# A change to a kernel

A Trainium2 kernel in Tile. Each change is traced through the code before it is run; then its result is given, and at the end why.

## The inputs

From the reference program:

~~~python
kernel_name = 'mk_decoder_preln_d1_seqx_r8_2d640b'
~~~

The reference program's inputs, by name, type and shape:

~~~text
x: float32 [8, 128, 512]
ctx_4096: float32 [8, 128, 512]
L0_attn_w_q: float32 [512, 4096]
L0_attn_w_k: float32 [512, 1024]
L0_attn_w_v: float32 [512, 1024]
L0_attn_w_o: float32 [4096, 512]
L0_ffn_gate_qweight: int32 [64, 1376]
L0_ffn_gate_scales: float16 [4, 1376]
L0_ffn_gate_zeros: int32 [4, 172]
L0_ffn_up_qweight: int32 [64, 1376]
L0_ffn_up_scales: float16 [4, 1376]
L0_ffn_up_zeros: int32 [4, 172]
L0_ffn_down_qweight: int32 [172, 512]
L0_ffn_down_scales: float16 [11, 512]
L0_ffn_down_zeros: int32 [11, 64]
~~~

## The kernel

This version passes the check below.

~~~python
from contextlib import ExitStack
import concourse.bass as bass
import concourse.tile as tile
from concourse import mybir
from concourse.masks import make_identity
from concourse._compat import with_exitstack
F32 = mybir.dt.float32
F32R = mybir.dt.float32r
F16 = mybir.dt.float16
BF16 = mybir.dt.bfloat16
I32 = mybir.dt.int32
I8 = mybir.dt.int8
AF = mybir.ActivationFunctionType
ALU = mybir.AluOpType
PSUM = bass.MemoryType.PSUM
P = 128
B = 8
H = 512
KT = 4
NG = 8
GH = 4
NH = 32
HB = 4
TH = 512
INTER = 1376
NFT = 11
EPS = 1e-5
SCALE = 128 ** -0.5
BIG = 3.0e38
NEG = -1.0e37
TINY = 1.0e-20
@with_exitstack
def tile_decoder(
    ctx: ExitStack,
    tc: tile.TileContext,
    x: bass.AP,
    cx: bass.AP,
    wq: bass.AP,
    wk: bass.AP,
    wv: bass.AP,
    wo: bass.AP,
    gq: bass.AP,
    gs: bass.AP,
    gz: bass.AP,
    uq: bass.AP,
    us: bass.AP,
    uz: bass.AP,
    dq: bass.AP,
    dsc: bass.AP,
    dz: bass.AP,
    out: bass.AP,
):
    nc = tc.nc
    def pool(name, bufs=1, **kw):
        return tc.alloc_tile_pool(name=name, bufs=bufs, **kw)
    const = pool("const")
    xres = pool("xres")
    small = pool("small", 4)
    nqp = pool("nq")
    ident = const.tile([P, P], F32, name="ident")
    make_identity(nc, ident)
    mask = const.tile([P, P], F32, name="mask")
    nc.gpsimd.memset(mask, 0.0)
    nc.gpsimd.affine_select(
        mask, mask, [[-1, P]], ALU.is_ge, NEG, base=0, channel_multiplier=1
    )
    mhalf = const.tile([P, 1], F32, name="mhalf")
    nc.vector.memset(mhalf, -0.5)
    sh = const.tile([P, 1], I32, name="sh")
    nc.gpsimd.iota(sh, [[0, 1]], base=0, channel_multiplier=1)
    nc.vector.tensor_scalar(sh, sh, 7, 2, ALU.bitwise_and, ALU.logical_shift_left)
    xr = [xres.tile([P, H], F32, name=f"xr{b}", tag=f"xr{b}") for b in range(B)]
    for b in range(B):
        nc.sync.dma_start(xr[b], x[b])
    def split(hi, lo, src, lo_eng=None):
        nc.scalar.copy(hi, src)
        (lo_eng or nc.vector).tensor_tensor(lo, src, hi.bitcast(F32), ALU.subtract)
    def mm3(ps, parts, start=True, stop=True):
        n = len(parts)
        for i, (lh, ll, rh, rl) in enumerate(parts):
            nc.tensor.matmul(ps, lh, rh, start=start and i == 0, stop=False)
            nc.tensor.matmul(ps, lh, rl, start=False, stop=False)
            nc.tensor.matmul(ps, ll, rh, start=False, stop=stop and i == n - 1)
    def layernorm(dst, src):
        st = small.tile([P, 6], F32, name="st", tag="st")
        mv = small.tile([P, 2], F32, name="mv", tag="mv")
        nc.vector.bn_stats(st, src)
        nc.vector.bn_aggr(mv, st)
        rs = small.tile([P, 1], F32, name="rs", tag="rs")
        nc.vector.tensor_scalar(rs, mv[:, 1:2], EPS, None, ALU.add)
        rstd = small.tile([P, 1], F32, name="rstd", tag="rstd")
        nc.gpsimd.tensor_tensor(rstd, rs, mhalf, ALU.pow)
        nc.vector.tensor_scalar(dst, src, mv[:, 0:1], rstd, ALU.subtract, ALU.mult)
    psum = pool("psum", space=PSUM)
    BANKS = {"j": 2, "s": 2, "t": 1, "a": 1, "o": 2}
    def bank(tag, shape, name):
        return psum.tile(shape, F32, name=name, tag=tag, bufs=BANKS[tag])
    work = pool("work", 2)
    vp = pool("v", 8)
    kp = pool("k", 2)
    wop = pool("wo", 5)
    qp = pool("q", 6)
    hp = pool("hT", side="right")
    wqp = pool("wq", 5, side="right")
    wkp = pool("wk", 1, side="right")
    wvp = pool("wv", 1, side="right")
    rawp = pool("raw", 4, side="right")
    hT = [
        [hp.tile([P, KT, TH], F32R, name=f"hT{p}{h}", tag=f"hT{p}{h}") for h in range(2)]
        for p in "hl"
    ]
    def prep(wpool, shape, src, name):
        raw = rawp.tile(shape, F32, name="raw", tag="raw")
        nc.sync.dma_start(raw, src)
        hi = wpool.tile(shape, F32R, name=name + "h", tag=name + "h")
        lo = wpool.tile(shape, F32R, name=name + "l", tag=name + "l")
        split(hi, lo, raw, nc.gpsimd)
        return hi, lo
    wq_t, wk_t, wv_t, wo_t = {}, {}, {}, {}
    q_t, k_t, v_t = {}, {}, {}
    def prep_wq(h):
        wq_t[h] = prep(
            wqp,
            [P, KT, P],
            wq[:, h * P : (h + 1) * P].rearrange("(kt p) d -> p kt d", p=P),
            "wq",
        )
    def prep_wk(g):
        wk_t[g] = prep(
            wkp,
            [P, KT, P],
            wk[:, g * P : (g + 1) * P].rearrange("(kt p) d -> p kt d", p=P),
            "wk",
        )
    def prep_wv(pr, i):
        wv_t[pr, i] = prep(
            wvp,
            [P, 2, 2 * P],
            wv[i * 2 * P : (i + 1) * 2 * P, pr * 2 * P : (pr + 1) * 2 * P].rearrange(
                "(kt p) d -> p kt d", p=P
            ),
            f"wv{i}",
        )
    def prep_wo(h):
        wo_t[h] = prep(wop, [P, H], wo[h * P : (h + 1) * P, :], "wo")
    def transpose4(src, tag):
        ps = bank(tag, [P, KT, P], "ps_x")
        for k in range(KT):
            nc.tensor.transpose(ps[:, k, :], src[:, k * P : (k + 1) * P], ident)
        return ps
    def load_h(b):
        half, bb = divmod(b, HB)
        h1 = work.tile([P, H], F32, name="h1", tag="s")
        layernorm(h1, xr[b])
        ps = transpose4(h1, "j")
        cs = slice(bb * P, (bb + 1) * P)
        split(hT[0][half][:, :, cs], hT[1][half][:, :, cs], ps)
    def proj_q(g, half, j):
        h = g * GH + j
        wh, wl = wq_t[h]
        ps = bank("j", [P, TH], "ps_q")
        mm3(
            ps,
            [
                (wh[:, k, :], wl[:, k, :], hT[0][half][:, k, :], hT[1][half][:, k, :])
                for k in range(KT)
            ],
        )
        qh = qp.tile([P, TH], F32R, name="qh", tag="qh")
        ql = qp.tile([P, TH], F32R, name="ql", tag="ql")
        split(qh, ql, ps)
        q_t[half, j] = qh, ql
    def proj_k(g, half):
        wh, wl = wk_t[g]
        ps = bank("j", [P, HB, P], "ps_k")
        mm3(
            ps.rearrange("p b t -> p (b t)"),
            [
                (wh[:, k, :], wl[:, k, :], hT[0][half][:, k, :], hT[1][half][:, k, :])
                for k in range(KT)
            ],
        )
        k2 = kp.tile([P, HB, 2, P], F32R, name="k2", tag="k2")
        split(k2[:, :, 0, :], k2[:, :, 1, :], ps)
        k_t[half] = k2
    def proj_v(pr, b):
        half, bb = divmod(b, HB)
        cs = slice(bb * P, (bb + 1) * P)
        ps = bank("j", [P, 2 * P], "ps_v")
        parts = []
        for k in range(KT):
            wh, wl = wv_t[pr, k // 2]
            parts.append(
                (
                    hT[0][half][:, k, cs],
                    hT[1][half][:, k, cs],
                    wh[:, k % 2, :],
                    wl[:, k % 2, :],
                )
            )
        mm3(ps, parts)
        vh = vp.tile([P, 2 * P], F32R, name="vh", tag="vh")
        vl = vp.tile([P, 2 * P], F32R, name="vl", tag="vl")
        split(vh, vl, ps)
        v_t[pr, b] = vh, vl
    def softmax_rows(s, psums, nheads, masked):
        negm = small.tile([P, nheads], F32, name="negm", tag="negm")
        sums = small.tile([P, nheads], F32, name="sums", tag="sums")
        rec = small.tile([P, nheads], F32, name="rec", tag="rec")
        j = 0
        for ps in psums:
            n = ps.shape[1]
            if masked:
                nc.vector.tensor_tensor(
                    s[:, j : j + n, :],
                    ps[:, :, P : 2 * P],
                    mask.unsqueeze(1).to_broadcast([P, n, P]),
                    ALU.add,
                )
            else:
                nc.scalar.copy(s[:, j : j + n, :], ps[:, :, P : 2 * P])
            for i in range(n):
                nc.vector.tensor_tensor_reduce(
                    s[:, j + i, :],
                    ps[:, i, 0:P],
                    s[:, j + i, :],
                    -SCALE,
                    BIG,
                    ALU.add,
                    ALU.min,
                    negm[:, j + i : j + i + 1],
                )
            j += n
        for i in range(nheads):
            nc.scalar.activation(
                s[:, i, :],
                s[:, i, :],
                AF.Exp,
                bias=negm[:, i : i + 1],
                scale=-1.0,
                accum_out=sums[:, i : i + 1],
            )
        nc.vector.reciprocal(rec, sums)
        nc.vector.tensor_tensor(
            s, s, rec.unsqueeze(2).to_broadcast([P, nheads, P]), ALU.mult
        )
    st_p = {}
    st_t = {}
    st_a = {}
    def att_s(g, b):
        half, bb = divmod(b, HB)
        k2 = k_t[half]
        cs = slice(bb * P, (bb + 1) * P)
        pss = []
        for jp in range(2):
            ps = bank("s", [P, 2, 2 * P], "ps_sc")
            for i in range(2):
                qh, ql = q_t[half, 2 * jp + i]
                rhs = k2[:, bb, :, :].rearrange("p a t -> p (a t)")
                nc.tensor.matmul(ps[:, i, :], qh[:, cs], rhs, start=True, stop=False)
                nc.tensor.matmul(ps[:, i, :], ql[:, cs], rhs, start=False, stop=True)
            pss.append(ps)
        s = work.tile([P, GH, P], F32, name="s", tag="s")
        softmax_rows(s, pss, GH, True)
        st_p[g, b] = s
    def att_t(g, b):
        pr = st_p.pop((g, b))
        ps = bank("t", [P, GH, P], "ps_pt")
        for j in range(GH):
            nc.tensor.transpose(ps[:, j, :], pr[:, j, :], ident)
        th = work.tile([P, GH * P], F32R, name="th", tag="th")
        tl = work.tile([P, GH * P], F32R, name="tl", tag="tl")
        split(th, tl, ps.rearrange("p a t -> p (a t)"))
        st_t[g, b] = th, tl
    def att_v(g, b):
        th, tl = st_t.pop((g, b))
        vh, vl = v_t[g // 2, b]
        cs = slice((g % 2) * P, (g % 2 + 1) * P)
        ps = bank("a", [P, GH * P], "ps_at")
        mm3(ps, [(vh[:, cs], vl[:, cs], th, tl)])
        ah = work.tile([P, GH * P], F32R, name="ah", tag="ah")
        al = work.tile([P, GH * P], F32R, name="al", tag="al")
        split(ah, al, ps)
        st_a[g, b] = ah, al
    def att_o(g, b):
        ah, al = st_a.pop((g, b))
        ps = bank("o", [P, H], "ps_o")
        parts = []
        for j in range(GH):
            wh, wl = wo_t[g * GH + j]
            js = slice(j * P, (j + 1) * P)
            parts.append((ah[:, js], al[:, js], wh, wl))
        mm3(ps, parts)
        nc.vector.tensor_tensor(xr[b], ps, xr[b], ALU.add)
    n8 = {
        "g": nqp.tile([P, KT, INTER], I8, name="n8g"),
        "u": nqp.tile([P, KT, INTER], I8, name="n8u"),
        "d": nqp.tile([P, NFT, H], I8, name="n8d"),
    }
    quant = {
        "g": (gq, gz, gs, KT, INTER),
        "u": (uq, uz, us, KT, INTER),
        "d": (dq, dz, dsc, NFT, H),
    }
    sT = {}
    rT = {}
    def col_scales(m):
        _, _, src, ngr, n = quant[m]
        nt = (n + P - 1) // P
        sT[m] = nqp.tile([P, nt, ngr], F32, name="sT" + m)
        nc.gpsimd.memset(sT[m], 1.0)
        for c0 in range(0, n, H):
            cw = min(n - c0, H)
            s16 = rawp.tile([P, 2 * H], F16, name="s16", tag="raw")
            nc.sync.dma_start(s16[:ngr, :cw], src[:, c0 : c0 + cw])
            s32 = rawp.tile([P, H], F32, name="s32", tag="raw")
            nc.vector.tensor_copy(s32[:ngr, :cw], s16[:ngr, :cw])
            for k in range(0, cw, P):
                w = min(P, cw - k)
                ps = bank("j", [P, 16], "ps_st")
                nc.tensor.transpose(ps[:w, :ngr], s32[:ngr, k : k + w], ident[:ngr, :ngr])
                nc.scalar.copy(sT[m][:w, (c0 + k) // P, :], ps[:w, :ngr])
        rT[m] = nqp.tile([P, nt, ngr], F32, name="rT" + m)
        nc.vector.tensor_scalar(rT[m], sT[m], 0.0, TINY, ALU.is_equal, ALU.mult)
        nc.vector.tensor_tensor(sT[m], sT[m], rT[m], ALU.add)
        nc.vector.reciprocal(rT[m], sT[m])
        nc.vector.tensor_tensor(
            rT[m][:, :, : ngr - 1], sT[m][:, :, : ngr - 1], rT[m][:, :, 1:], ALU.mult
        )
    def dequant(m, g, c0, c1):
        qsrc, zsrc, _, _, _ = quant[m]
        n = c1 - c0
        rows = min(16, qsrc.shape[0] - g * 16)
        p = rows * 8
        qr = rawp.tile([P, H], I32, name="qr", tag="raw")
        nc.sync.dma_start(
            qr[:p, :n],
            qsrc[g * 16 : g * 16 + rows, c0:c1]
            .rearrange("r n -> r () n")
            .to_broadcast([rows, 8, n]),
        )
        zw = rawp.tile([P, H // 8], I32, name="zw", tag="zw", bufs=2)
        nc.sync.dma_start(zw[:p, : n // 8], zsrc[g : g + 1, c0 // 8 : c1 // 8].to_broadcast([p, n // 8]))
        zi = rawp.tile([P, H // 8, 8], I32, name="zi", tag="zi", bufs=1)
        for e in range(8):
            nc.vector.tensor_scalar(
                zi[:p, : n // 8, e],
                zw[:p, : n // 8],
                4 * e,
                15,
                ALU.logical_shift_right,
                ALU.bitwise_and,
            )
        qi = rawp.tile([P, H], I32, name="qi", tag="qi", bufs=1)
        nc.vector.tensor_scalar(
            qi[:p, :n], qr[:p, :n], sh[:p], 15, ALU.logical_shift_right, ALU.bitwise_and
        )
        nc.vector.scalar_tensor_tensor(
            n8[m][:p, g, c0:c1],
            qi[:p, :n],
            -1.0,
            zi[:p, : n // 8, :].rearrange("p a e -> p (a e)"),
            ALU.add,
            ALU.subtract,
        )
    chunks = []
    for m in "gud":
        _, _, _, ngr, n = quant[m]
        for g in range(ngr):
            for c0 in range(0, n, H):
                chunks.append((m, g, c0, min(n, c0 + H)))
    prep_wk(0)
    for j in range(GH):
        prep_wq(j)
    for b in range(HB):
        load_h(b)
    prep_wv(0, 0)
    prep_wv(0, 1)
    proj_k(0, 0)
    for j in range(GH):
        proj_q(0, 0, j)
    for b in range(HB):
        proj_v(0, b)
    for b in range(HB, B):
        load_h(b)
    for j in range(GH):
        prep_wo(j)
    fl = {}
    xt = {"x": "j", "s": "s", "o": "o"}
    def x0(b):
        c = xa.tile([P, H], F32, name="c", tag="c")
        nc.sync.dma_start(c, cx[b])
        ch = xa.tile([P, H], F32R, name="ch", tag="ch", bufs=3)
        cl = xa.tile([P, H], F32R, name="cl", tag="cl", bufs=3)
        split(ch, cl, c, nc.gpsimd)
        psc = transpose4(c, xt["x"])
        c2 = xa.tile([P, KT, 2, P], F32R, name="c2", tag="c2")
        split(c2[:, :, 0, :], c2[:, :, 1, :], psc)
        fl["c", b] = ch, cl, c2
    def xA(b):
        h2 = xa.tile([P, H], F32, name="h2", tag="c")
        layernorm(h2, xr[b])
        psq = transpose4(h2, xt["x"])
        qh = xa.tile([P, KT, P], F32R, name="xqh", tag="xqh")
        ql = xa.tile([P, KT, P], F32R, name="xql", tag="xql", bufs=1)
        split(qh, ql, psq)
        fl["q", b] = qh, ql
    def xB(b):
        ch, cl, c2 = fl["c", b]
        qh, ql = fl.pop(("q", b))
        pss = bank(xt["s"], [P, 1, 2 * P], "ps_xs")
        for k in range(KT):
            rhs = c2[:, k, :, :].rearrange("p a t -> p (a t)")
            nc.tensor.matmul(pss[:, 0, :], qh[:, k, :], rhs, start=k == 0, stop=False)
            nc.tensor.matmul(pss[:, 0, :], ql[:, k, :], rhs, start=False, stop=k == KT - 1)
        s = xa.tile([P, 1, P], F32, name="xs", tag="xs")
        softmax_rows(s, [pss], 1, False)
        ph = xa.tile([P, P], F32R, name="xph", tag="xph")
        pl_ = xa.tile([P, P], F32R, name="xpl", tag="xpl")
        split(ph, pl_, s[:, 0, :])
        fl["p", b] = ph, pl_
    def xC(b):
        ch, cl, c2 = fl.pop(("c", b))
        ph, pl_ = fl.pop(("p", b))
        pso = bank(xt["o"], [P, H], "ps_xo")
        mm3(pso, [(ph, pl_, ch, cl)])
        nc.vector.tensor_tensor(xr[b], pso, xr[b], ALU.add)
    steps = [(g, b) for g in range(NG) for b in range(B)]
    att_s(0, 0)
    prev = None
    for i, (g, b) in enumerate(steps):
        half, bb = divmod(b, HB)
        if (g, b) == (NG - 1, HB):
            for pl in (rawp, wvp, wkp, wqp, hp):
                pl.release()
            ngu = pool("ngu", side="right", reuse_waits="tile")
            xa = pool("xa", 2, side="right", reuse_waits="tile")
            nf = {m: ngu.tile([P, KT, INTER], F32R, name="nf" + m) for m in "gu"}
        att_t(g, b)
        ng, nhalf = (g, 1) if half == 0 else (g + 1, 0)
        def proj_piece():
            if ng >= NG:
                return
            if bb == 0:
                proj_k(ng, nhalf)
            proj_q(ng, nhalf, bb)
            if ng % 2 == 0 and bb in (1, 2):
                for q in range(2):
                    proj_v(ng // 2, nhalf * HB + (bb - 1) * 2 + q)
        last = bb == HB - 1
        if i + 1 < len(steps) and not last:
            att_s(*steps[i + 1])
        if prev is not None:
            att_o(*prev)
        att_v(g, b)
        proj_piece()
        if i + 1 < len(steps) and last:
            att_s(*steps[i + 1])
        if half == 0 and g + 1 < NG:
            prep_wq((g + 1) * GH + bb)
            if bb == 1:
                prep_wk(g + 1)
            if g % 2 == 1 and bb in (2, 3):
                prep_wv((g + 1) // 2, bb - 2)
        if half == 1 and g + 1 < NG:
            prep_wo((g + 1) * GH + bb)
        if 8 <= i < 11:
            col_scales("gud"[i - 8])
        if i >= 12 and i - 12 < len(chunks):
            dequant(*chunks[i - 12])
        if g == NG - 1 and half == 1:
            x0(bb)
            xA(bb)
            if bb >= 1:
                xB(bb - 1)
            if bb >= 2:
                xC(bb - 2)
            for k in (2 * bb, 2 * bb + 1):
                m, gg = "gu"[k % 2], k // 2
                (nc.scalar.copy if k % 2 else nc.gpsimd.tensor_copy)(
                    nf[m][:, gg, :], n8[m][:, gg, :]
                )
        prev = (g, b)
    att_o(*prev)
    for pl in (qp, wop, kp, vp, work):
        pl.release()
    fw = pool("fw", reuse_waits="tile")
    fp = pool("fp", 2, reuse_waits="tile")
    h3 = {}
    def h3_load(b):
        half, bb = divmod(b, HB)
        if bb == 0:
            h3[half] = [
                fw.tile([P, KT, TH], F32R, name=f"h3{p}", tag=f"h3{p}", bufs=1) for p in "hl"
            ]
        t = fp.tile([P, H], F32, name="h3", tag="h3", bufs=1)
        layernorm(t, xr[b])
        ps = transpose4(t, "t")
        cs = slice(bb * P, (bb + 1) * P)
        split(h3[half][0][:, :, cs], h3[half][1][:, :, cs], ps)
    ring = ["j", "s", "o"]
    count = [0, 0]
    class Chain:
        def __init__(self, rounds, w, ratios, parts, finish):
            self.rounds, self.w, self.ratios = rounds, w, ratios
            self.parts, self.finish = parts, finish
        def emit(self, r):
            if r == 0:
                count[0] += 1
                self.ps = bank(ring[count[0] % 3], [P, TH], "ps_c")
            ps = self.ps[: self.w]
            lh, rh, rl = self.parts(r)
            nc.tensor.matmul(ps, lh, rh, start=r == 0, stop=False, skip_group_check=r > 0)
            nc.tensor.matmul(ps, lh, rl, start=False, stop=True, skip_group_check=r > 0)
            if r == self.rounds - 1:
                self.finish(ps)
                return
            sc = self.ratios[: self.w, r : r + 1]
            count[1] += 1
            if count[1] % 2:
                nc.scalar.activation(ps, ps, AF.Copy, scale=sc)
            else:
                nc.vector.tensor_scalar(ps, ps, sc, None, ALU.mult)
    sg_t = {}
    it_t = {}
    def gate_up(half, t, m):
        w = min(P, INTER - t * P)
        fs = slice(t * P, t * P + w)
        def parts(g):
            hh, hl = h3[half]
            return nf[m][:, g, fs], hh[:, g, :], hl[:, g, :]
        def finish(ps):
            sc = sT[m][:w, t, KT - 1 : KT]
            if m == "g":
                sg = fp.tile([P, TH], F32, name="sg", tag="sg")
                nc.scalar.activation(sg[:w], ps, AF.Silu, scale=sc)
                sg_t[half, t] = sg
                return
            sg = sg_t.pop((half, t))
            pr = fp.tile([P, TH], F32, name="pr", tag="pr")
            nc.vector.scalar_tensor_tensor(pr[:w], ps, sc, sg[:w], ALU.mult, ALU.mult)
            ih = fw.tile([P, TH], F32R, name="ih", tag="ih", bufs=NFT)
            il = fw.tile([P, TH], F32R, name="il", tag="il", bufs=NFT)
            split(ih[:w], il[:w], pr[:w], nc.gpsimd if t % 2 else nc.vector)
            it_t[half, t] = ih, il
        return Chain(KT, w, rT[m][:, t, :], parts, finish)
    nd_t = {}
    def down_w(half, g):
        w = min(P, INTER - g * P)
        t = fw.tile([P, H], F32R, name="nfd", tag="nfd", bufs=6)
        nc.gpsimd.tensor_copy(t[:w], n8["d"][:w, g, :])
        nd_t[half, g] = t
    def down(half, ct):
        cs = slice(ct * P, (ct + 1) * P)
        def parts(g):
            if (half, g) not in nd_t:
                down_w(half, g)
            w = min(P, INTER - g * P)
            ih, il = it_t[half, g]
            return nd_t[half, g][:w, cs], ih[:w], il[:w]
        def finish(ps):
            o = fp.tile([P, TH], F32, name="oT", tag="oT", bufs=4)
            sc = sT["d"][:, ct, NFT - 1 : NFT]
            if ct % 2:
                nc.scalar.activation(o, ps, AF.Copy, scale=sc)
            else:
                nc.vector.tensor_scalar(o, ps, sc, None, ALU.mult)
            pt = bank("t", [P, HB, P], "ps_f")
            for bb in range(HB):
                nc.tensor.transpose(pt[:, bb, :], o[:, bb * P : (bb + 1) * P], ident)
            o16 = fp.tile([P, HB, P], F16, name="o16", tag="o16")
            nc.scalar.copy(o16, pt)
            for bb in range(HB):
                b = half * HB + bb
                nc.vector.tensor_tensor(xr[b][:, cs], xr[b][:, cs], o16[:, bb, :], ALU.add)
                nc.sync.dma_start(out[b][:, cs], xr[b][:, cs])
        return Chain(NFT, P, rT["d"][:, ct, :], parts, finish)
    xt.update(x="t", s="a", o="a")
    xB(3)
    xC(2)
    x0(4)
    xA(4)
    h3_load(0)
    h3_load(1)
    xC(3)
    xB(4)
    x0(5)
    xA(5)
    h3_load(2)
    h3_load(3)
    NC = 2 * NFT
    events = []
    D0, G1 = NC, NC + NFT
    D1 = G1 + NC
    for half, (gs_, ds_) in enumerate([(0, D0), (G1, D1)]):
        for c in range(NC):
            ch = gate_up(half, c // 2, "gu"[c % 2])
            for r in range(KT):
                events.append((gs_ + c + r, 1, c, lambda ch=ch, r=r: ch.emit(r)))
        for ct in range(KT):
            ch = down(half, ct)
            for r in range(NFT):
                events.append((ds_ + ct + r, 1, NC + ct, lambda ch=ch, r=r: ch.emit(r)))
        for g in range(4):
            events.append((ds_ - 6 + g, 2, 0, lambda half=half, g=g: down_w(half, g)))
    xs = [
        lambda: (xC(4), xB(5)),
        lambda: (x0(6), xA(6)),
        lambda: (xC(5), xB(6)),
        lambda: (x0(7), xA(7)),
        lambda: (xC(6), xB(7)),
        lambda: xC(7),
    ]
    for k, f in enumerate(xs):
        events.append((2 * k + 1, 2, 1, f))
    for bb in range(HB):
        events.append((D0 + 3 + bb, 2, 1, lambda bb=bb: h3_load(HB + bb)))
    for e in sorted(events, key=lambda e: e[:3]):
        e[3]()
    for pl in (xa, ngu, fp, fw, psum, nqp, small, xres, const):
        pl.release()
_INS = [
    "x",
    "ctx_4096",
    "L0_attn_w_q",
    "L0_attn_w_k",
    "L0_attn_w_v",
    "L0_attn_w_o",
    "L0_ffn_gate_qweight",
    "L0_ffn_gate_scales",
    "L0_ffn_gate_zeros",
    "L0_ffn_up_qweight",
    "L0_ffn_up_scales",
    "L0_ffn_up_zeros",
    "L0_ffn_down_qweight",
    "L0_ffn_down_scales",
    "L0_ffn_down_zeros",
]
_OUTS = [((8, 128, 512), "float32")]
def kernel(**inputs):
    import numpy as _np
    import concourse.bacc as _bacc
    import concourse.tile as _tile
    from concourse import mybir as _mybir
    from concourse.bass_utils import run_bass_kernel_spmd as _run
    nc = _bacc.Bacc("TRN2", target_bir_lowering=False, num_devices=1)
    arrays, args = {}, []
    for name in _INS:
        a = _np.ascontiguousarray(inputs[name])
        arrays[f"in_{name}_dram"] = a
        args.append(
            nc.dram_tensor(
                f"in_{name}_dram", a.shape, _mybir.dt.from_np(a.dtype), kind="ExternalInput"
            ).ap()
        )
    for i, (shape, dtype) in enumerate(_OUTS):
        dt = _mybir.dt.from_np(_np.dtype(dtype))
        args.append(nc.dram_tensor(f"out_{i}_dram", shape, dt, kind="ExternalOutput").ap())
    with _tile.TileContext(nc, schedule_with_timeline_sim=True) as tc:
        tile_decoder(tc, *args)
    r = _run(nc, [arrays], core_ids=[0])
    got = tuple(r.results[0][f"out_{i}_dram"] for i in range(len(_OUTS)))
    return got[0]
~~~

## The check

Each version is built for the chip and then run in the instruction-level simulator with its race detector on. The run must end, and the outputs must be finite and agree with the reference within bounds. A version can fail by a data race, a semaphore race, a deadlock, NaN or inf, wrong values, a read of memory that it has not written, or a refusal by the build. The simulator fills memory that was never written with NaN and refuses most reads of bytes that still belong to an earlier tile. Tile gives a tile its slot at its first write; tiles of one tag take their slots in the order in which the code first writes them, while other ready work may be reordered; a deadlock over slots is found when the kernel is built. The race detector takes semaphore waits and drains, with what follows from them, as order. Queue order serves between TensorE's matmuls and transposes, except in the row-tile case below; on another engine it does not order a compute instruction's write after an earlier compute instruction's read, whatever the distance. It also counts as data races, when nothing orders them, two engines on one PSUM bank and 32-partition quadrant, reads included; two matmuls from different row tiles of one tiling mode into one bank and quadrant; and two Pool instructions in which different Q7 cores both read or both write the same 16 partitions, the cores being counted from each operand's start partition. A wait on an engine's compute instruction covers its earlier compute instructions. Most reads of SBUF or PSUM bytes last written under another tensor's name are refused, padding included.

## Change 1, to the kernel above

~~~diff
--- before.py
+++ after.py
@@ -29,6 +29,7 @@
 BIG = 3.0e38
 NEG = -1.0e37
 TINY = 1.0e-20
+WARM = 14
 @with_exitstack
 def tile_decoder(
     ctx: ExitStack,
@@ -70,8 +71,6 @@
     nc.gpsimd.iota(sh, [[0, 1]], base=0, channel_multiplier=1)
     nc.vector.tensor_scalar(sh, sh, 7, 2, ALU.bitwise_and, ALU.logical_shift_left)
     xr = [xres.tile([P, H], F32, name=f"xr{b}", tag=f"xr{b}") for b in range(B)]
-    for b in range(B):
-        nc.sync.dma_start(xr[b], x[b])
     def split(hi, lo, src, lo_eng=None):
         nc.scalar.copy(hi, src)
         (lo_eng or nc.vector).tensor_tensor(lo, src, hi.bitcast(F32), ALU.subtract)
@@ -81,7 +80,7 @@
             nc.tensor.matmul(ps, lh, rh, start=start and i == 0, stop=False)
             nc.tensor.matmul(ps, lh, rl, start=False, stop=False)
             nc.tensor.matmul(ps, ll, rh, start=False, stop=stop and i == n - 1)
-    def layernorm(dst, src):
+    def layernorm(dst, src, by_act=False):
         st = small.tile([P, 6], F32, name="st", tag="st")
         mv = small.tile([P, 2], F32, name="mv", tag="mv")
         nc.vector.bn_stats(st, src)
@@ -90,7 +89,12 @@
         nc.vector.tensor_scalar(rs, mv[:, 1:2], EPS, None, ALU.add)
         rstd = small.tile([P, 1], F32, name="rstd", tag="rstd")
         nc.gpsimd.tensor_tensor(rstd, rs, mhalf, ALU.pow)
-        nc.vector.tensor_scalar(dst, src, mv[:, 0:1], rstd, ALU.subtract, ALU.mult)
+        if by_act:
+            nmr = small.tile([P, 1], F32, name="nmr", tag="nmr")
+            nc.vector.tensor_scalar(nmr, mv[:, 0:1], rstd, -1.0, ALU.mult, ALU.mult)
+            nc.scalar.activation(dst, src, AF.Identity, bias=nmr, scale=rstd)
+        else:
+            nc.vector.tensor_scalar(dst, src, mv[:, 0:1], rstd, ALU.subtract, ALU.mult)
     psum = pool("psum", space=PSUM)
     BANKS = {"j": 2, "s": 2, "t": 1, "a": 1, "o": 2}
     def bank(tag, shape, name):
@@ -109,21 +113,22 @@
         [hp.tile([P, KT, TH], F32R, name=f"hT{p}{h}", tag=f"hT{p}{h}") for h in range(2)]
         for p in "hl"
     ]
-    def prep(wpool, shape, src, name):
+    def prep(wpool, shape, src, name, lo_eng=None):
         raw = rawp.tile(shape, F32, name="raw", tag="raw")
         nc.sync.dma_start(raw, src)
         hi = wpool.tile(shape, F32R, name=name + "h", tag=name + "h")
         lo = wpool.tile(shape, F32R, name=name + "l", tag=name + "l")
-        split(hi, lo, raw, nc.gpsimd)
+        split(hi, lo, raw, lo_eng or nc.gpsimd)
         return hi, lo
     wq_t, wk_t, wv_t, wo_t = {}, {}, {}, {}
     q_t, k_t, v_t = {}, {}, {}
-    def prep_wq(h):
+    def prep_wq(h, lo_eng=None):
         wq_t[h] = prep(
             wqp,
             [P, KT, P],
             wq[:, h * P : (h + 1) * P].rearrange("(kt p) d -> p kt d", p=P),
             "wq",
+            lo_eng,
         )
     def prep_wk(g):
         wk_t[g] = prep(
@@ -148,41 +153,40 @@
         for k in range(KT):
             nc.tensor.transpose(ps[:, k, :], src[:, k * P : (k + 1) * P], ident)
         return ps
-    def load_h(b):
+    def load_h(b, tag="s", by_act=False):
         half, bb = divmod(b, HB)
-        h1 = work.tile([P, H], F32, name="h1", tag="s")
-        layernorm(h1, xr[b])
-        ps = transpose4(h1, "j")
+        h1 = work.tile([P, H], F32, name="h1", tag=tag)
+        layernorm(h1, xr[b], by_act)
+        ps = transpose4(h1, "o")
         cs = slice(bb * P, (bb + 1) * P)
         split(hT[0][half][:, :, cs], hT[1][half][:, :, cs], ps)
-    def proj_q(g, half, j):
-        h = g * GH + j
-        wh, wl = wq_t[h]
-        ps = bank("j", [P, TH], "ps_q")
+    def proj(ps, w, half, cs):
+        wh, wl = w
         mm3(
             ps,
             [
-                (wh[:, k, :], wl[:, k, :], hT[0][half][:, k, :], hT[1][half][:, k, :])
+                (wh[:, k, :], wl[:, k, :], hT[0][half][:, k, cs], hT[1][half][:, k, cs])
                 for k in range(KT)
             ],
         )
+    def proj_q(g, half, j, pieces=(slice(0, TH),)):
+        ps = bank("j", [P, TH], "ps_q")
         qh = qp.tile([P, TH], F32R, name="qh", tag="qh")
         ql = qp.tile([P, TH], F32R, name="ql", tag="ql")
-        split(qh, ql, ps)
         q_t[half, j] = qh, ql
-    def proj_k(g, half):
-        wh, wl = wk_t[g]
+        for cs in pieces:
+            proj(ps[:, cs], wq_t[g * GH + j], half, cs)
+            split(qh[:, cs], ql[:, cs], ps[:, cs])
+            yield
+    def proj_k(g, half, pieces=((0, HB),)):
         ps = bank("j", [P, HB, P], "ps_k")
-        mm3(
-            ps.rearrange("p b t -> p (b t)"),
-            [
-                (wh[:, k, :], wl[:, k, :], hT[0][half][:, k, :], hT[1][half][:, k, :])
-                for k in range(KT)
-            ],
-        )
         k2 = kp.tile([P, HB, 2, P], F32R, name="k2", tag="k2")
-        split(k2[:, :, 0, :], k2[:, :, 1, :], ps)
         k_t[half] = k2
+        for b0, b1 in pieces:
+            cs = slice(b0 * P, b1 * P)
+            proj(ps[:, b0:b1, :].rearrange("p b t -> p (b t)"), wk_t[g], half, cs)
+            split(k2[:, b0:b1, 0, :], k2[:, b0:b1, 1, :], ps[:, b0:b1, :])
+            yield
     def proj_v(pr, b):
         half, bb = divmod(b, HB)
         cs = slice(bb * P, (bb + 1) * P)
@@ -244,6 +248,9 @@
         nc.vector.tensor_tensor(
             s, s, rec.unsqueeze(2).to_broadcast([P, nheads, P]), ALU.mult
         )
+    def run(gen):
+        for _ in gen:
+            pass
     st_p = {}
     st_t = {}
     st_a = {}
@@ -369,16 +376,38 @@
         for g in range(ngr):
             for c0 in range(0, n, H):
                 chunks.append((m, g, c0, min(n, c0 + H)))
+    warm = const.tile([P, TH], BF16, name="warm")
+    nc.vector.memset(warm, 0.0)
+    ps = bank("a", [P, TH], "ps_w")
+    for _ in range(WARM):
+        nc.tensor.matmul(ps, warm[:, :P], warm, start=True, stop=True)
+    def load_x(b):
+        nc.sync.dma_start(xr[b], x[b])
+    load_x(0)
+    load_x(1)
     prep_wk(0)
-    for j in range(GH):
-        prep_wq(j)
-    for b in range(HB):
-        load_h(b)
+    load_x(2)
+    load_x(3)
+    prep_wq(0)
+    kgen = proj_k(0, 0, ((0, 2), (2, 4)))
+    qgen = proj_q(0, 0, 0, (slice(0, 2 * P), slice(2 * P, 4 * P)))
+    load_h(0, "s", True)
+    load_h(1, "th", True)
+    next(kgen)
+    next(qgen)
+    prep_wq(1, nc.vector)
+    load_h(2, "ah", True)
+    load_h(3, "tl", True)
+    next(kgen)
+    next(qgen)
+    prep_wq(2)
+    prep_wq(3, nc.vector)
     prep_wv(0, 0)
     prep_wv(0, 1)
-    proj_k(0, 0)
-    for j in range(GH):
-        proj_q(0, 0, j)
+    for j in range(1, GH):
+        run(proj_q(0, 0, j))
+    for b in range(HB, B):
+        load_x(b)
     for b in range(HB):
         proj_v(0, b)
     for b in range(HB, B):
@@ -386,12 +415,12 @@
     for j in range(GH):
         prep_wo(j)
     fl = {}
-    xt = {"x": "j", "s": "s", "o": "o"}
+    xt = {"x": "j", "s": "j", "o": "j"}
     def x0(b):
         c = xa.tile([P, H], F32, name="c", tag="c")
         nc.sync.dma_start(c, cx[b])
-        ch = xa.tile([P, H], F32R, name="ch", tag="ch", bufs=3)
-        cl = xa.tile([P, H], F32R, name="cl", tag="cl", bufs=3)
+        ch = xa.tile([P, H], F32R, name="ch", tag="ch")
+        cl = xa.tile([P, H], F32R, name="cl", tag="cl")
         split(ch, cl, c, nc.gpsimd)
         psc = transpose4(c, xt["x"])
         c2 = xa.tile([P, KT, 2, P], F32R, name="c2", tag="c2")
@@ -425,25 +454,52 @@
         pso = bank(xt["o"], [P, H], "ps_xo")
         mm3(pso, [(ph, pl_, ch, cl)])
         nc.vector.tensor_tensor(xr[b], pso, xr[b], ALU.add)
+    free = [
+        i
+        for i in range(8, 62)
+        if not ((i // 4) % 4 in (0, 3) and i % 4 in (1, 2))
+    ]
+    chunk_steps = free[: len(chunks)]
+    nf = {}
+    def nf_load(m, t):
+        w = min(P, INTER - t * P)
+        if t < 5:
+            nf[m, t] = wqp.tile(
+                [P, KT, P], F32R, name="nf", tag={"g": "wqh", "u": "wql"}[m]
+            )
+        else:
+            nf[m, t] = fw.tile([P, KT, P], F32R, name="nf", tag="nf", bufs=12)
+        eng = nc.gpsimd.tensor_copy if t < 5 or m == "g" else nc.scalar.copy
+        eng(nf[m, t][:, :, :w], n8[m][:, :, t * P : t * P + w])
+    h3 = {}
+    def h3_load(b, tag="j"):
+        half, bb = divmod(b, HB)
+        if bb == 0:
+            h3[half] = [
+                hp.tile([P, KT, TH], F32R, name=f"h3{p}", tag=f"hT{p}{half}") for p in "hl"
+            ]
+        t = xa.tile([P, H], F32, name="h3", tag="c") if half == 0 else fp.tile([P, H], F32, name="h3", tag="h3", bufs=1)
+        layernorm(t, xr[b])
+        ps = transpose4(t, tag)
+        cs = slice(bb * P, (bb + 1) * P)
+        split(h3[half][0][:, :, cs], h3[half][1][:, :, cs], ps)
     steps = [(g, b) for g in range(NG) for b in range(B)]
     att_s(0, 0)
     prev = None
     for i, (g, b) in enumerate(steps):
         half, bb = divmod(b, HB)
-        if (g, b) == (NG - 1, HB):
-            for pl in (rawp, wvp, wkp, wqp, hp):
+        if (g, b) == (NG - 1, 1):
+            for pl in (rawp, wvp, wkp):
                 pl.release()
-            ngu = pool("ngu", side="right", reuse_waits="tile")
             xa = pool("xa", 2, side="right", reuse_waits="tile")
-            nf = {m: ngu.tile([P, KT, INTER], F32R, name="nf" + m) for m in "gu"}
         att_t(g, b)
         ng, nhalf = (g, 1) if half == 0 else (g + 1, 0)
         def proj_piece():
             if ng >= NG:
                 return
             if bb == 0:
-                proj_k(ng, nhalf)
-            proj_q(ng, nhalf, bb)
+                run(proj_k(ng, nhalf))
+            run(proj_q(ng, nhalf, bb))
             if ng % 2 == 0 and bb in (1, 2):
                 for q in range(2):
                     proj_v(ng // 2, nhalf * HB + (bb - 1) * 2 + q)
@@ -460,44 +516,33 @@
             prep_wq((g + 1) * GH + bb)
             if bb == 1:
                 prep_wk(g + 1)
-            if g % 2 == 1 and bb in (2, 3):
-                prep_wv((g + 1) // 2, bb - 2)
         if half == 1 and g + 1 < NG:
             prep_wo((g + 1) * GH + bb)
-        if 8 <= i < 11:
-            col_scales("gud"[i - 8])
-        if i >= 12 and i - 12 < len(chunks):
-            dequant(*chunks[i - 12])
-        if g == NG - 1 and half == 1:
-            x0(bb)
-            xA(bb)
-            if bb >= 1:
-                xB(bb - 1)
-            if bb >= 2:
-                xC(bb - 2)
-            for k in (2 * bb, 2 * bb + 1):
-                m, gg = "gu"[k % 2], k // 2
-                (nc.scalar.copy if k % 2 else nc.gpsimd.tensor_copy)(
-                    nf[m][:, gg, :], n8[m][:, gg, :]
-                )
+        if g % 2 == 0 and half == 1 and bb >= 2 and g + 2 < NG:
+            prep_wv(g // 2 + 1, bb - 2)
+        if 3 <= i < 6:
+            col_scales("gud"[i - 3])
+        if i in chunk_steps:
+            dequant(*chunks[chunk_steps.index(i)])
+        if g == NG - 1:
+            if 3 <= b:
+                xC(b - 3)
+            if 2 <= b:
+                xB(b - 2)
+            if 1 <= b:
+                x0(b - 1)
+                xA(b - 1)
+            if 4 <= b:
+                h3_load(b - 4)
+            if b < 5:
+                for m in "gu":
+                    nf_load(m, b)
         prev = (g, b)
     att_o(*prev)
     for pl in (qp, wop, kp, vp, work):
         pl.release()
     fw = pool("fw", reuse_waits="tile")
     fp = pool("fp", 2, reuse_waits="tile")
-    h3 = {}
-    def h3_load(b):
-        half, bb = divmod(b, HB)
-        if bb == 0:
-            h3[half] = [
-                fw.tile([P, KT, TH], F32R, name=f"h3{p}", tag=f"h3{p}", bufs=1) for p in "hl"
-            ]
-        t = fp.tile([P, H], F32, name="h3", tag="h3", bufs=1)
-        layernorm(t, xr[b])
-        ps = transpose4(t, "t")
-        cs = slice(bb * P, (bb + 1) * P)
-        split(h3[half][0][:, :, cs], h3[half][1][:, :, cs], ps)
     ring = ["j", "s", "o"]
     count = [0, 0]
     class Chain:
@@ -525,10 +570,9 @@
     it_t = {}
     def gate_up(half, t, m):
         w = min(P, INTER - t * P)
-        fs = slice(t * P, t * P + w)
         def parts(g):
             hh, hl = h3[half]
-            return nf[m][:, g, fs], hh[:, g, :], hl[:, g, :]
+            return nf[m, t][:, g, :w], hh[:, g, :], hl[:, g, :]
         def finish(ps):
             sc = sT[m][:w, t, KT - 1 : KT]
             if m == "g":
@@ -547,7 +591,7 @@
     nd_t = {}
     def down_w(half, g):
         w = min(P, INTER - g * P)
-        t = fw.tile([P, H], F32R, name="nfd", tag="nfd", bufs=6)
+        t = late[0].tile([P, H], F32R, name="nfd", tag="nfd", bufs=6)
         nc.gpsimd.tensor_copy(t[:w], n8["d"][:w, g, :])
         nd_t[half, g] = t
     def down(half, ct):
@@ -559,7 +603,7 @@
             ih, il = it_t[half, g]
             return nd_t[half, g][:w, cs], ih[:w], il[:w]
         def finish(ps):
-            o = fp.tile([P, TH], F32, name="oT", tag="oT", bufs=4)
+            o = late[0].tile([P, TH], F32, name="oT", tag="oT", bufs=4)
             sc = sT["d"][:, ct, NFT - 1 : NFT]
             if ct % 2:
                 nc.scalar.activation(o, ps, AF.Copy, scale=sc)
@@ -568,7 +612,7 @@
             pt = bank("t", [P, HB, P], "ps_f")
             for bb in range(HB):
                 nc.tensor.transpose(pt[:, bb, :], o[:, bb * P : (bb + 1) * P], ident)
-            o16 = fp.tile([P, HB, P], F16, name="o16", tag="o16")
+            o16 = late[0].tile([P, HB, P], F16, name="o16", tag="o16", bufs=2)
             nc.scalar.copy(o16, pt)
             for bb in range(HB):
                 b = half * HB + bb
@@ -576,18 +620,10 @@
                 nc.sync.dma_start(out[b][:, cs], xr[b][:, cs])
         return Chain(NFT, P, rT["d"][:, ct, :], parts, finish)
     xt.update(x="t", s="a", o="a")
-    xB(3)
-    xC(2)
-    x0(4)
-    xA(4)
-    h3_load(0)
-    h3_load(1)
-    xC(3)
-    xB(4)
-    x0(5)
-    xA(5)
-    h3_load(2)
-    h3_load(3)
+    late = []
+    def free_xa():
+        xa.release()
+        late.append(pool("late", side="right", reuse_waits="tile"))
     NC = 2 * NFT
     events = []
     D0, G1 = NC, NC + NFT
@@ -604,20 +640,21 @@
         for g in range(4):
             events.append((ds_ - 6 + g, 2, 0, lambda half=half, g=g: down_w(half, g)))
     xs = [
-        lambda: (xC(4), xB(5)),
-        lambda: (x0(6), xA(6)),
-        lambda: (xC(5), xB(6)),
-        lambda: (x0(7), xA(7)),
+        lambda: (xC(5), xB(6), x0(7), xA(7)),
         lambda: (xC(6), xB(7)),
         lambda: xC(7),
+        free_xa,
     ]
     for k, f in enumerate(xs):
-        events.append((2 * k + 1, 2, 1, f))
+        events.append((k, 0, 1, f))
     for bb in range(HB):
-        events.append((D0 + 3 + bb, 2, 1, lambda bb=bb: h3_load(HB + bb)))
+        events.append((D0 - 8 + 2 * bb, 2, 1, lambda bb=bb: h3_load(HB + bb, "t")))
+    for t in range(5, NFT):
+        for k, m in enumerate("gu"):
+            events.append((2 * (t - 5) + k, 2, 0, lambda m=m, t=t: nf_load(m, t)))
     for e in sorted(events, key=lambda e: e[:3]):
         e[3]()
-    for pl in (xa, ngu, fp, fw, psum, nqp, small, xres, const):
+    for pl in (late[0], wqp, hp, fp, fw, psum, nqp, small, xres, const):
         pl.release()
 _INS = [
     "x",
~~~

### Trace

1. The diff, hunk by hunk.
- `WARM = 14`: a constant.
- The `xr` loads move into `load_x`.
- `layernorm(..., by_act)`: new tag `nmr` in `small`; a ScalarE `AF.Identity` writes `dst`.
- `prep`/`prep_wq`: optional `lo_eng`.
- `load_h`: selectable `work` tag; PSUM tag "o" instead of "j".
- `proj_q`, `proj_k`: generators over column pieces, plus `proj` and `run`.
- Prologue: a BF16 `warm` tile, 14 matmuls into bank "a", interleaved loads and projections.
- `xt` is all "j"; `ch`/`cl` drop from 3 buffers to 2.
- `chunk_steps`, `nf_load` (tags `wqh`/`wql`, then `fw` tag `nf`, 12 buffers); `h3_load` on the `hT` tags.
- Release of `rawp, wvp, wkp` at (7, 1); `wqp` and `hp` live on; `prep_wv` and `col_scales` move; cross-attention starts at (7, 1).
- Tail: `late` replaces `xa`; events are retimed; the release list changes.

2. Warm matmuls. `nc.vector.memset(warm, 0.0)` writes all 512 columns before `nc.tensor.matmul(ps, warm[:, :P], warm, start=True, stop=True)`. The output is 512 fp32, one bank. Nothing reads it, and `att_v` opens "a" with `start=True`. The Trainium skill's page on PSUM says a `first_mm` matmul clears the bank's bits and overwrites, so no residue survives.

3. `by_act`. `nmr` is `mean * rstd * -1`, so ScalarE forms `rstd*x - mean*rstd`. Both pointer operands are [P, 1] in SBUF, legal for ACTIVATE's scale and bias. `rstd` and `nmr` are written before it, and Tile supplies the waits. `h1` under tags `th`, `ah`, `tl` is 2048 bytes, as are those tags' tiles, and is written whole before the transposes.

4. Generators. Does any caller drop the body? The prologue uses `next` twice for each of two two-piece generators; every other call is in `run(...)`. The first `next(kgen)` follows `load_h(1)`, so columns 0:256 of `hT` exist; the second follows `load_h(3)`, so 256:512 exist. `prep_wk(0)` and `prep_wq(0)` precede both.
Can "j" deadlock? It has two slots, `ps_k` and `ps_q` hold both, and between them only `load_h` allocates PSUM, now from "o". The next "j" request follows both second pieces. No cycle.

5. Two groups in one bank. Piece two issues `start=True` while columns 0:256 hold finished sums. It clears bits, not data, and piece one has no later matmul. The split's ScalarE and VectorE reads share the tensor and bank with the next matmul, and Tile serialises such a pair. Closed.

6. `prep_wv` at g=0, 2, 4 with b=6, 7 gives pairs 1, 2, 3. Pair 0 is last read at g=0, b=2, and pair 1 is first needed at g=1, b=5. Pair 2 is written at g=2, b=6, after pair 1's last read at g=2, b=2. With one buffer each, no wait points forward.

7. Dequant timing. There are 12 + 12 + 11 = 35 chunks. Free steps per block of four from i=8: 4,2,2,4,4,2,2,4,4,2,2,4. The running sum reaches 32 after block 48..51, so chunks 33 to 35 fall at i=52, 53, 54. `rawp` is released at i=57. `prep_wo` ends at i=55, `prep_wq` at i=51, and the last `wk` read is `proj_k(7, 1)` at i=56. All uses precede the release, and `n8` is complete before `nf_load` at i=56.

8. `nf_load` on the `wq` slots. Five slots hold heads 27..31 at i=56. `nf` for b=0 takes head 27's slot, last read at g=6, b=3. b=1 takes head 28's, last read by `proj_q(7,1,0)` at b=0; b=4 takes head 31's, read at b=3. Every release precedes the request. For t=5..10 the 12 `nf` slots serve exactly 12 tiles, loaded at times 0..11 and first read at times 10..21. At t=10 both the write and the read stop at `:w`, 96 columns.

9. `h3` on the `hT` tags. `h3_load(0)` at (7, 4) takes the `hT..0` slots. Half 0 was last read by `proj_q(7,0,3)` at (6, 7). Half 1 is last read at (7, 3), and `h3_load(4, "t")` comes at event time 14. Gate chains for half 1 start at 33, after time 20. Closed.

10. Cross-attention order. At step b: `att_o(7, b-1)`, then `xC(b-3)`, `xB(b-2)`, `x0(b-1)`, `xA(b-1)`, `h3_load(b-4)`. At b=1, `xA(0)` follows the final `att_o(7,0)`. At b=4, `h3_load(0)` follows `xC(0)` of b=3. At b=7, `xC(4)`, `xB(5)` and `xA(6)` run. The events finish with `xC(5), xB(6), x0(7)`, `xC(6), xB(7)` and `xC(7)` at times 0, 1, 2.
Do two `ch` buffers suffice? At b=3 `xC(0)` drops the first set before `x0(2)` requests a slot; in the tail `xC(5)` precedes `x0(7)`. Two are live at once.

11. Pool order. The right side is `hp, wqp, wkp, wvp, rawp`; the release list pops three, `xa` sits on `wqp`, `free_xa` pops it and `late` takes its place. The end pops `late, wqp, hp`; the left pops `fp, fw`. `late[0]` exists from time 3; `down_w` first runs at 16. Half 1 of `h3_load` uses `fp`, so nothing touches `xa` after time 3.

12. Space while `xa` is live, bytes per partition.
- `const` 2112, `xres` 16384, `small` 8 tags × 4 × 32 = 1024, `nq` 16640 + 1152 = 17792: 37312.
- `work` 20480, `v` 16384, `k` 8192, `wo` 20480, `q` 24576: left 127424.
- `hp` 32768, `wqp` 20480: 180672.
- `xa`: `c` 4096, `ch` 4096, `cl` 4096, `c2` 8192, `xqh` 4096, `xql` 2048, `xs` 1024, `xph` 1024, `xpl` 1024 = 29696.
The total is 210368. The Trainium skill's page on SBUF gives about 208 KiB usable: about 2,500 to spare. The prologue layout needs 205760. In the tail the left is 37312 + 69632 + 10240 = 117184, and with 82944 on the right 200128. `late` needs 22528, less than `xa`. It fits, narrowly.

13. PSUM in the tail. A chain at time T takes the slot of chain T-6, finished at T-3. `x0`/`xA`/`h3_load` use "t", `xB`/`xC` use "a", each tile drained within its call. No circular wait appears.

14. Weighing. No step leaves a fault. The tightest points are the roughly 2,500 spare bytes, which rest on an approximate limit, and the reuse of `wq` slots by `nf`. The riskiest new access is the b=4 `nf_load` over head 31's tile, closed by `run(proj_q(ng, nhalf, bb))` having read that head at b=3. The forecast is a pass, with a space refusal as the main residual risk.

Verdict before the run: it passes the check (chance of passing: 82 in 100).

### Result

The version passed the check.

## Why change 1 passed

A near version deadlocked:

~~~text
DeadlockException: Deadlock detected!
Tile zi_1644 (needed by I-1645, InstTensorScalarPtr from kernel.py::353) is waiting for a slot of tag 'zi' (without tag= or offset=, a tile's tag is its name) of pool 'raw' (bufs=1); all of that tag's slots are held by zi_1542.
Tile zw_1834 (needed by I-1835, InstDMACopy from kernel.py::350) is waiting for a slot of tag 'zw' (without tag= or offset=, a tile's tag is its name) of pool 'raw' (bufs=2); all of that tag's slots are held by zw_1642, zw_1738.
Tile ps_x_252 (needed by I-253, InstMatmult from kernel.py::154) is waiting for a slot of tag 'j' of pool 'psum' (bufs=2); all of that tag's slots are held by ps_k_201, ps_q_217.
[cut]
~~~

From that version to this one:

~~~diff
--- before.py
+++ after.py
@@ -158,5 +158,5 @@
         h1 = work.tile([P, H], F32, name="h1", tag=tag)
         layernorm(h1, xr[b], by_act)
-        ps = transpose4(h1, "j")
+        ps = transpose4(h1, "o")
         cs = slice(bb * P, (bb + 1) * P)
         split(hT[0][half][:, :, cs], hT[1][half][:, :, cs], ps)
@@ -526,11 +526,11 @@
             dequant(*chunks[chunk_steps.index(i)])
         if g == NG - 1:
+            if 3 <= b:
+                xC(b - 3)
+            if 2 <= b:
+                xB(b - 2)
             if 1 <= b:
                 x0(b - 1)
                 xA(b - 1)
-            if 2 <= b:
-                xB(b - 2)
-            if 3 <= b:
-                xC(b - 3)
             if 4 <= b:
                 h3_load(b - 4)
@@ -641,7 +641,6 @@
             events.append((ds_ - 6 + g, 2, 0, lambda half=half, g=g: down_w(half, g)))
     xs = [
-        lambda: (x0(7), xA(7), xB(6)),
-        lambda: (xC(5), xB(7)),
-        lambda: xC(6),
+        lambda: (xC(5), xB(6), x0(7), xA(7)),
+        lambda: (xC(6), xB(7)),
         lambda: xC(7),
         free_xa,
~~~

The easiest place to break is the split prologue. `kgen` and `qgen` each keep one `psum` tile open across two pieces. After the first `next(kgen)` and `next(qgen)`, `ps_k` and `ps_q` hold both slots of "j", since `BANKS` gives `"j": 2`.

The second pieces read columns 256:512 of `hT`. `load_h(2, "ah", True)` and `load_h(3, "tl", True)` produce those columns, each through a PSUM tile from `transpose4`. `ps = transpose4(h1, "o")` draws it from another tag, which has two slots of its own, so both loads finish. The second pieces run, `ps_k` and `ps_q` free "j", and the later `proj_q` calls get slots.

With `transpose4(h1, "j")` the cycle closes. The message says so: `ps_x_252` waits for tag 'j', "all of that tag's slots are held by ps_k_201, ps_q_217". By code order that tile is likely the one of `load_h(2)`, because the first two loads precede both generators' first matmuls. The `zi` and `zw` waits are likely downstream.

The deciding rule: a slot is freed only after the tile's last access, so when a tag's slots are all held, the last accesses of their tiles must not all depend on a later request for that tag. The build refuses this, so nothing reaches a chip.

The trace in hindsight. The forecast was right. Step 4 decided it: it counted the two "j" slots as held by `ps_k` and `ps_q` and closed the cycle with `load_h` "now from "o"".

Step 13 is false where it says "A chain at time T takes the slot of chain T-6". At T=33 no chain starts at 27; by the count, that chain is the 27th and reuses the slot of the 21st, which started at 20 and finished at 23. The slots are still free in time.

The space totals recount: 210368, 205760 and 200128 bytes. The pass settles that the 210368 bytes in step 12, held against an approximate limit, fit in this build.

To carry over. When a projection is split into pieces that keep a PSUM tile open between them, count the tag's slots held at that point and check that the work feeding the next piece takes its PSUM from a tag with a free slot.
